# A change to a kernel

A Trainium2 kernel in raw Bass. Each change is traced through the code before it is run; then its result is given, and at the end why.

## The inputs

From the reference program:

~~~python
kernel_name = 'mk_adaln_d1_jaxref_r8_98c7db'
~~~

The reference program's inputs, by name, type and shape:

~~~text
L0_attn_x: float32 [4, 512, 128]
L0_attn_w_q: float32 [128, 128]
L0_attn_w_k: float32 [128, 128]
L0_attn_w_v: float32 [128, 128]
L0_attn_g_q: float32 [8]
L0_attn_g_k: float32 [8]
L0_attn_w_o: float32 [128, 128]
L0_attn_b_o: float32 [128]
L0_attn_gamma: float32 [128]
L0_attn_beta: float32 [128]
L0_ffn_Ws: float32 [128, 8]
L0_ffn_bs: float32 [8]
L0_ffn_Wg: float32 [8, 128, 344]
L0_ffn_Wu: float32 [8, 128, 344]
L0_ffn_Wd: float32 [8, 344, 128]
L0_c: float32 [4, 128]
L0_wmod: float32 [128, 768]
~~~

## The kernel

This version passes the check below. Parts that the changes do not touch are left out, as marked.

~~~python
from contextlib import ExitStack
import concourse.bass as bass
from concourse import mybir
ALU = mybir.AluOpType
ACT = mybir.ActivationFunctionType
AX_X = mybir.AxisListType.X
F32 = mybir.dt.float32
F32R = mybir.dt.float32r
I32 = mybir.dt.int32
U32 = mybir.dt.uint32
BF16 = mybir.dt.bfloat16
P = 128
HEADS = 16
QUADS = 4
LANES = 4
THRESHOLD = 0.27
SHARPNESS = 15.0
LN_EPS = 1e-5
NORM_EPS = 1e-12
RSQRT_MAGIC = 0x5F3759DF
def adaln_block(nc, x, w_q, w_k, w_v, g_q, g_k, w_o, b_o, gamma, beta, Ws, bs, Wg, Wu, Wd, c, wmod, out):
    B, T, D = x.shape
    HD = D // HEADS
    TT = T // P
    E, _, F = Wg.shape
    FC = -(-F // P)
    FLAST = F - (FC - 1) * P
    NT = B * TT
    TOP = 2
    NK = TOP * NT
    SLOTS = NK + E - 1
    GRING = 7
    AHEAD = GRING - 1
    STEPS = QUADS * TT
    GATE_STEP, TURN_STEP, OPERAND_STEPS = 9, 10, (12, 13, 14, 15)
    NG = 2 * HEADS
    PROJ = 3 * D + NG
    assert D == P and HD == 8 and T == TT * P and LANES * QUADS == HEADS and TT == 4
    ctx = ExitStack()
    with ctx:
        def sb(name, shape, dt=F32):
            return ctx.enter_context(nc.sbuf_tensor(name, shape, dt))
        def sem(name):
            return ctx.enter_context(nc.semaphore(name))
        tanh = sb("tanh", [P, 4, 2, T])
        wm = tanh[:, 0].rearrange("p a t -> p (a t)")[:, 0:6 * D]
        silub = tanh[:, 1].rearrange("p a t -> p (a t)")[:, 0:B * P].rearrange("p (b q) -> p b q", b=B)
        sg = tanh[:, 2, :, 0:F]
        hid = tanh[:, 3, :, 0:FC * P]
        ident = sb("ident", [P, P])
        ones = sb("ones", [P, 1])
        mhalf = sb("mhalf", [P, TT])
        tanh_bias = sb("tanh_bias", [P, 1])
        wproj = sb("wproj", [P, PROJ])
        wqk = wproj[:, 0:2 * D]
        wgate = wproj[:, 2 * D:2 * D + NG]
        wvp = wproj[:, 2 * D + NG:PROJ]
        wv = sb("wv", [P, D])
        head32 = sb("head32", [P, 32])
# ... lines 60 to 69 left out
        mod = sb("mod", [P, B, 6, D])
# ... lines 71 to 83 left out
        h2rows = nc.dram_tensor("h2rows", (NT * P, D), F32, kind="Internal").ap()
        yrows = nc.dram_tensor("yrows", ((NK + SLOTS) * P, D), F32, kind="Internal").ap()
# ... lines 86 to 94 left out
        proj = sb("proj", [P, TT, PROJ])
        sq = sb("sq", [P, TT, 2 * D])
        ss = sb("ss", [P, TT * NG])
        yr = sb("yr", [P, TT * NG])
        yt = sb("yt", [P, TT * NG])
        dots = sb("dots", [P, TT, NG])
        gt = sb("gt", [P, TT, NG])
# ... lines 102 to 105 left out
        QA = sb("QA", [P, QUADS, TT * P], F32R)
        KA = sb("KA", [P, QUADS, TT * P], F32R)
        GQT = sb("GQT", [P, TT * P])
# ... lines 109 to 131 left out
        before = sb("before", [P, NT + 1, E], BF16)
# ... lines 133 to 157 left out
        S = ctx.enter_context(nc.psum_tensor("S", [P, 2, 2, 512], F32))
        AV = ctx.enter_context(nc.psum_tensor("AV", [P, 512], F32))
        R = ctx.enter_context(nc.psum_tensor("R", [P, 3, 512], F32))
        s_c, s_wm, s_wqkv, s_small, s_bo = sem("s_c"), sem("s_wm"), sem("s_wqkv"), sem("s_small"), sem("s_bo")
        s_x = [sem(f"s_x{b}") for b in range(B)]
        s_wo = sem("s_wo")
        s_raw = [sem("s_raw0"), sem("s_raw1")]
        out_stored = sem("out_stored")
        ident_ready = sem("ident_ready")
        consts_ready = sem("consts_ready")
        silu_c_ready = sem("silu_c_ready")
        silu_b_ready = sem("silu_b_ready")
        mod_copied = sem("mod_copied")
        mod_ready = sem("mod_ready")
        spread_ready = sem("spread_ready")
        wgate_ready = sem("wgate_ready")
        wvp_ready = sem("wvp_ready")
        gab_ready = sem("gab_ready")
# ... lines 176 to 182 left out
        sq_ready = sem("sq_ready")
        rn_ready = sem("rn_ready")
# ... lines 185 to 187 left out
        dots_ready = sem("dots_ready")
# ... lines 189 to 193 left out
        ring_full = sem("ring_full")
        ring_free = sem("ring_free")
        ring_free_act = sem("ring_free_act")
# ... lines 197 to 229 left out
        TURNS = range(-3, SLOTS)
        def turn_parts(m):
            return 0 if m >= 0 else FC, FC + 1 if m + 3 < SLOTS else FC
        def turn_bank(m):
            k0, k1 = turn_parts(m)
            return (AV[:], R[:, 2])[m % 2][:, k0 * P:k1 * P].rearrange("p (k q) -> p k q", q=P)
# ... lines 236 to 238 left out
        NW = 2 * E
        block = ctx.enter_context(nc.Block())
        USE = {}
        order = []
        def use(*key):
            USE[key] = len(order)
            order.append(key)
        def by_scalar(key):
            return key[0] == "q" or (key[0] == "mod" and key[1:] != (0, 0))
        def freed(*key):
            mine = by_scalar(key)
            count = sum(1 for k in order[:USE[key] + 1] if by_scalar(k) == mine)
            return (ring_free_act if mine else ring_free), count
        def operand_uses(b, i):
            use("q", b, i)
            use("k", b, i)
        for b in range(B):
            use("mod", b, 0)
            use("mod", b, 1)
            if b == 0:
                use("h", 0)
                use("hn", 0)
        for tt in range(TT):
            use("qkv", 0, tt)
        use("qT", 0)
        use("kT", 0)
        for i in range(QUADS):
            operand_uses(0, i)
        for b in range(B):
            more = b + 1 < B
            if more:
                use("h", b + 1)
                use("hn", b + 1)
                use("qkv", b + 1, 0)
            if b >= 1:
                use("wo", b - 1)
            if more:
                for tt in range(1, TT):
                    use("qkv", b + 1, tt)
            use("gate", b)
            use("csum", b)
            if b >= 1:
                use("h2T", b - 1)
                use("logit", b - 1)
            if more:
                use("qT", b + 1)
                use("kT", b + 1)
                for i in range(QUADS):
                    operand_uses(b + 1, i)
# ... lines 288 to 291 left out
        def _(sp):
            sp.dma_start(wm[:], wmod).then_inc(s_wm, 16)
            sp.dma_start(xin[:, 0], xs[:, 0]).then_inc(s_x[0], 16)
            sp.dma_start(wqk[:, 0:D], w_q).then_inc(s_wqkv, 16)
# ... lines 296 to 306 left out
            for n in range(3 * E):
                if n >= 2:
                    sp.wait_ge(wlo, n - 1)
                if n < NW:
                    W = Wg if n < E else Wu
# ... lines 312 to 329 left out
        def _(pool):
            g = nc.gpsimd
            chain = [0]
            def link(ins):
                chain[0] += 1
                ins.then_inc(pool_chain, 1)
                pool.wait_ge(pool_chain, chain[0])
            link(g.memset(ident[:], 0.0))
            g.affine_select(out=ident[:], in_=ident[:], compare_op=ALU.not_equal, fill=1.0, base=0,
                            pattern=[[-1, P]], channel_multiplier=1).then_inc(ident_ready, 1)
            g.memset(mhalf[:], -0.5)
            g.memset(gvz[:], 0.0)
            g.memset(wraw[:], 0.0)
            g.memset(tanh_bias[:], -THRESHOLD * SHARPNESS)
            g.memset(ones[:], 1.0)
            g.memset(onesq[:], 1.0)
            g.memset(before[:, 0], 0.0)
            link(g.memset(tri[:], 1.0))
# ... lines 348 to 358 left out
            g.iota(iota8[:], [[1, E]], base=0, channel_multiplier=0,
                   allow_small_or_imprecise_dtypes=True).then_inc(consts_ready, 1)
            pool.wait_ge(s_wqkv, 48)
            g.tensor_copy(wvp.rearrange("p (j i d) -> p i j d", j=LANES, i=QUADS),
                          wv[:].rearrange("p (i j d) -> p i j d", i=QUADS, j=LANES)).then_inc(wvp_ready, 1)
            def power(dst, src, ready, n):
                pool.wait_ge(ready, n)
                return g.tensor_tensor(dst, src, mhalf[:], ALU.pow)
            def weights(n):
                pool.wait_ge(wsplit, n + 1)
                if n < NW:
                    hi, lo = ((wgh, wgl), (wuh, wul))[n // E]
                    e = n % E
                    g.tensor_tensor(lo[:, e], wraw[:, n % 2, 0:F], hi[:, e].bitcast(F32),
                                    ALU.subtract).then_inc(wlo, 1)
                else:
                    e = n - NW
                    g.tensor_tensor(wdl[:, e].rearrange("p k d -> p (k d)"), wraw[:, n % 2],
                                    wdh[:, e].rearrange("p k d -> p (k d)").bitcast(F32),
                                    ALU.subtract).then_inc(wlo, 1)
            def norm(b, which):
                power(rstd[:], ve[:], var_ready, 2 * b + which + 1).then_inc(rstd_ready, 1)
            def squares(b, half):
                t0, t1 = half * TT // 2, (half + 1) * TT // 2
                pool.wait_ge(*freed("qkv", b, t1 - 1))
                if b >= 1:
                    pool.wait_ge(rn_ready, b)
                g.tensor_tensor(sq[:, t0:t1], proj[:, t0:t1, 0:2 * D], proj[:, t0:t1, 0:2 * D],
                                ALU.mult).then_inc(sq_ready, 1)
            def unit_qk(b):
                pool.wait_ge(rn_ready, b + 1)
                q = proj[:, :, 0:2 * D].rearrange("p t (g d) -> p t g d", d=HD)
                g.tensor_tensor(q, q, yr[:].rearrange("p (t g) -> p t g", t=TT).unsqueeze(3).to_broadcast(
                    [P, TT, NG, HD]), ALU.mult).then_inc(qn_ready, 1)
            def gated(b):
                pool.wait_ge(gate_ready, b + 1)
                if b >= 1:
                    pool.wait_ge(ring_full, USE[("csum", b - 1)] + 1)
                    pool.wait_ge(gvz_ready, QUADS * b)
                for tt in range(TT):
                    gk = gate[:, tt, HEADS:NG].rearrange("p (i j) -> p j i", j=LANES)
                    last = g.tensor_tensor(gv[:, tt].rearrange("p (j i d) -> p j i d", j=LANES, d=HD),
                                           proj[:, tt, 2 * D + NG:PROJ].rearrange(
                                               "p (j i d) -> p j i d", j=LANES, d=HD),
                                           gk.unsqueeze(3).to_broadcast([P, LANES, QUADS, HD]), ALU.mult)
                last.then_inc(gv_ready, 1)
                for tt in range(TT):
                    gq = gate[:, tt, 0:HEADS].rearrange("p (i j) -> p j i", j=LANES)
                    last = g.tensor_copy(gqe[:, tt].rearrange("p (j i d) -> p j i d", j=LANES, d=HD),
                                         gq.unsqueeze(3).to_broadcast([P, LANES, QUADS, HD]))
                last.then_inc(gqe_ready, 1)
            def residual(b):
                if b >= 1:
                    pool.wait_ge(var2_ready, b)
                g.tensor_tensor(xb[:], xin[:, b], gab[:, b].unsqueeze(1).to_broadcast([P, TT, D]),
                                ALU.add).then_inc(xb_ready, 1)
            def store_h2(b):
                pool.wait_ge(h2_ready, b + 1)
                pool.dma_start(h2rows[TT * P * b:TT * P * (b + 1)].rearrange("(t p) d -> p t d", p=P),
                               h2[:]).then_inc(h2_stored, 16)
            def norm2(b):
                power(rstd2[:], ve2[:], var2_ready, b + 1).then_inc(rstd2_ready, 1)
            norm(0, 0)
            norm(0, 1)
            gated(0)
            norm(1, 0)
            norm(1, 1)
            for b in range(B):
                more = b + 1 < B
                n = 3 * E // B * b
                if b >= 1:
                    residual(b - 1)
                weights(n)
                if b >= 1:
# ... lines 433 to 461 left out
            def gather(j):
                if j >= GRING:
                    pool.wait_ge(turn_done, j - GRING + 1)
                pool.indirect_dma_start(xg[:, j % GRING], None, h2rows,
                                        bass.IndirectOffsetOnAxis(ap=gidx[:, j:j + 1], axis=0)
                                        ).then_inc(gathered[j % GRING], 16)
            for j in range(AHEAD):
                gather(j)
            for j in range(SLOTS):
# ... lines 471 to 473 left out
                pool.indirect_dma_start(yrows, bass.IndirectOffsetOnAxis(ap=sidx[:, j:j + 1], axis=0),
                                        yv[:, j % GRING], None).then_inc(scattered[j % GRING], 16)
        @block.scalar
        def _(act):
            a = nc.scalar
            with nc.allow_non_contiguous_dma(reason="small transposed and column loads"):
                act.dma_start(cT[:], c.rearrange("b d -> d b")).then_inc(s_c, 16)
                act.dma_start(gam[:], gamma.rearrange("(d a) -> d a", a=1)).then_inc(s_small, 16)
                act.dma_start(bet[:], beta.rearrange("(d a) -> d a", a=1)).then_inc(s_small, 16)
            act.dma_start(gqk[:, 0], g_q.partition_broadcast(P)).then_inc(s_small, 16)
            act.dma_start(gqk[:, 1], g_k.partition_broadcast(P)).then_inc(s_small, 16)
            act.dma_start(ws[:], Ws).then_inc(s_small, 16)
            act.dma_start(bsb[:], bs.partition_broadcast(P)).then_inc(s_small, 16)
            act.wait_ge(s_c, 16)
            a.activation(siluc[:], cT[:], ACT.Silu).then_inc(silu_c_ready, 1)
            def gates(b):
                act.wait_ge(dots_ready, b + 1)
                if b >= 1:
                    act.wait_ge(gate_ready, b)
                a.activation(gt[:], dots[:], ACT.Tanh, scale=0.5).then_inc(gt_ready, 1)
            def full(*key):
                act.wait_ge(ring_full, USE[key] + 1)
                return R[:, USE[key] % 3]
            def turned_qk(b):
                for a, name in enumerate(("qT", "kT")):
                    r = full(name, b)
                    if b >= 1:
                        act.wait_ge(ring_full, USE[("k", b - 1, QUADS - 1)] + 1)
                    if b == 0:
                        act.wait_ge(spread_ready, 1)
                    a_hi = qkT_hi[:, a]
                    nc.scalar.activation(a_hi, r[:], ACT.Copy).then_inc(hi_ready, 1)
            def operand(b, i):
                r = full("q", b, i)
                if b >= 1:
                    act.wait_ge(scores_ready, 2 * (STEPS * (b - 1) + TT * (i + 1)))
                a.activation(QA[:, i], r[:], ACT.Copy).then_inc(ring_free_act, 1)
            for b in range(B):
                for half in range(2):
                    if (b, half) != (0, 0):
                        r = full("mod", b, half)
                        a.activation(mod[:, b, 3 * half:3 * half + 3].rearrange("p a d -> p (a d)"),
                                     r[:, 0:3 * D], ACT.Copy).then_inc(ring_free_act, 1)
            gates(0)
            turned_qk(0)
            for i in range(QUADS):
                operand(0, i)
            act.wait_ge(consts_ready, 1)
            for b in range(B):
                more = b + 1 < B
                for s in range(STEPS):
                    for pr in range(2):
                        n = 2 * (STEPS * b + s) + pr
                        act.wait_ge(scores_ready, n + 1)
                        if n >= 4:
                            act.wait_ge(av_done, (n - 4) // 2 + 1)
                        a.activation(tanh[:, n % 4], S[:, pr], ACT.Tanh, bias=tanh_bias[:, 0:1],
                                     scale=SHARPNESS).then_inc(tanh_ready, 1)
                    if s == GATE_STEP and more:
                        gates(b + 1)
                    if s == TURN_STEP and more:
                        turned_qk(b + 1)
                    if s in OPERAND_STEPS and more:
                        operand(b + 1, OPERAND_STEPS.index(s))
            act.wait_ge(dl_ready, 1)
            a.activation(th[:], dl[:], ACT.Tanh, scale=0.5).then_inc(th_ready, 1)
            def turn_hi(m):
                k0, k1 = turn_parts(m)
                act.wait_ge(turn_done, m + 4)
                a.activation(turned_hi[:, m % 3, k0:k1], turn_bank(m), ACT.Copy).then_inc(turned_hi_ready, 1)
            turn_hi(-3)
            turn_hi(-2)
            for j in range(SLOTS + 1):
                if j < SLOTS:
                    act.wait_ge(gu_ready, j + 1)
                    if j >= 2:
                        act.wait_ge(hid_ready, j - 1)
                    a.activation(sg[:, j % 2], S[:, j % 2, 0, 0:F], ACT.Silu).then_inc(silu_ready, 1)
                turn_hi(j - 1)
            for b in range(B):
                act.wait_ge(y_loaded[b], 16 * TOP)
                for tt in range(TT):
                    n = TT * b + tt
# ... lines 557 to 559 left out
        def _(dve):
            v = nc.vector
            chain = [0]
            def link(ins):
                chain[0] += 1
                ins.then_inc(dve_chain, 1)
                dve.wait_ge(dve_chain, chain[0])
            def full(*key):
                dve.wait_ge(ring_full, USE[key] + 1)
                return R[:, USE[key] % 3]
            dve.wait_ge(ident_ready, 1)
# ... lines 571 to 579 left out
            dve.wait_ge(silu_c_ready, 1)
            v.tensor_copy(silub, siluc[:].unsqueeze(2).to_broadcast([P, B, P])).then_inc(silu_b_ready, 1)
            dve.wait_ge(s_wqkv, 48)
            dve.wait_ge(s_small, 96)
# ... lines 584 to 586 left out
            v.tensor_reduce(wgate, sq[:, 0].rearrange("p (g d) -> p g d", d=HD), AX_X, ALU.add
                            ).then_inc(wgate_ready, 1)
            def mod_first():
                r = full("mod", 0, 0)
                v.tensor_copy(mod[:, 0, 0], r[:, 0:D])
                v.tensor_copy(mod[:, 0, 2], r[:, 2 * D:3 * D])
                v.tensor_scalar(mod[:, 0, 1], r[:, D:2 * D], 1.0, None, ALU.add).then_inc(ring_free, 1)
                dve.wait_ge(ring_free, 1)
            def mod_scales():
                dve.wait_ge(*freed("mod", B - 1, 1))
                v.tensor_scalar(mod[:, 1:B, 1], mod[:, 1:B, 1], 1.0, None, ALU.add)
                link(v.tensor_scalar(mod[:, :, 4], mod[:, :, 4], 1.0, None, ALU.add))
            def mod_gates(half):
                m = mod[:, :, 3 * half + 2]
                if half == 1:
                    dve.wait_ge(mod_ready, 1)
                v.tensor_scalar(h2[:], m, 0.0, 0.5, ALU.is_ge, ALU.subtract)
                link(v.scalar_tensor_tensor(h2T[:], m, -1.0, m, ALU.mult, ALU.max))
                link(v.tensor_scalar(h2T[:], h2T[:], 0.25, 2.0, ALU.max, ALU.mult))
                v.tensor_tensor(m, h2[:], h2T[:], ALU.mult).then_inc(mod_ready, 1)
            def stats(src, st, mv, ve, var_sem):
                for tt in range(TT):
                    last = v.bn_stats(st[:, tt], src[:, tt])
                link(last)
                for tt in range(TT):
                    last = v.bn_aggr(mv[:, tt], st[:, tt])
                link(last)
                v.tensor_scalar(ve[:], mv[:, :, 1], LN_EPS, None, ALU.add).then_inc(var_sem, 1)
            def normalize(dst, src, mv, rstd, ready, n):
                dve.wait_ge(ready, n)
                for tt in range(TT):
                    last = v.tensor_scalar(dst[:, tt], src[:, tt], mv[:, tt, 0:1], rstd[:, tt:tt + 1],
                                           ALU.subtract, ALU.mult)
                return last
            def prep_norms(b):
                dve.wait_ge(s_x[b], 16)
                stats(xin[:, b], st, mv, ve, var_ready)
                if b == 0:
                    mod_first()
                else:
                    dve.wait_ge(ring_full, USE[("hn", b - 1)] + 1)
                for tt in range(TT):
                    last = v.scalar_tensor_tensor(hh[:, tt], xin[:, b, tt], mv[:, tt, 0:1], mod[:, b, 1],
                                                  ALU.subtract, ALU.mult)
                link(last)
                dve.wait_ge(rstd_ready, 2 * b + 1)
                for tt in range(TT):
                    last = v.scalar_tensor_tensor(hh[:, tt], hh[:, tt], rstd[:, tt:tt + 1], mod[:, b, 0],
                                                  ALU.mult, ALU.add)
                link(last)
                stats(hh, st, mv, ve, var_ready)
                normalize(hn, hh, mv, rstd, rstd_ready, 2 * b + 2).then_inc(hn_ready, 1)
            def prep_xT(b):
                r = full("h", b)
                if b >= 1:
                    dve.wait_ge(ring_full, USE[("qkv", b - 1, TT - 1)] + 1)
                v.tensor_copy(hT.rearrange("p t d -> p (t d)"), r[:]).then_inc(ring_free, 1)
                r = full("hn", b)
                v.tensor_scalar(xnT.rearrange("p t d -> p (t d)"), r[:], gam[:, 0:1], bet[:, 0:1], ALU.mult,
                                ALU.add).then_inc(ring_free, 1)
            def prep_qkv(b, tt):
                if b >= 1:
                    dve.wait_ge(gv_ready, b)
                    dve.wait_ge(ring_full, USE[("kT", b - 1)] + 1)
                r = full("qkv", b, tt)
                v.tensor_copy(proj[:, tt], r[:, 0:PROJ]).then_inc(ring_free, 1)
            def prep_rn(b):
                if b >= 1:
                    dve.wait_ge(sq_ready, 2 * b)
                link(v.tensor_reduce(ss[:], sq[:].rearrange("p t (g d) -> p (t g) d", d=HD), AX_X, ALU.add))
                link(v.tensor_scalar(ss[:], ss[:], NORM_EPS * NORM_EPS, None, ALU.max))
                link(v.tensor_scalar(yt[:].bitcast(I32), ss[:].bitcast(I32), 1, None, ALU.arith_shift_right))
                if b >= 2:
                    dve.wait_ge(qn_ready, b - 1)
                link(v.tensor_scalar(yr[:].bitcast(I32), yt[:].bitcast(I32), -1.0, float(RSQRT_MAGIC),
                                     ALU.mult, ALU.add))
                for it in range(3):
                    link(v.tensor_tensor(yt[:], yr[:], yr[:], ALU.mult))
                    link(v.tensor_tensor(yt[:], yt[:], ss[:], ALU.mult))
                    link(v.tensor_scalar(yt[:], yt[:], -0.5, 1.5, ALU.mult, ALU.add))
                    last = v.tensor_tensor(yr[:], yr[:], yt[:], ALU.mult)
                    if it < 2:
                        link(last)
                last.then_inc(rn_ready, 1)
                dve.wait_ge(rn_ready, b + 1)
            def prep_dots(b):
                if b >= 1:
                    dve.wait_ge(gt_ready, b)
                v.tensor_tensor(dots[:], proj[:, :, 2 * D:2 * D + NG], yr[:].rearrange("p (t g) -> p t g", t=TT),
                                ALU.mult).then_inc(dots_ready, 1)
            def prep_lo(b):
                for a, name in enumerate(("qT", "kT")):
                    dve.wait_ge(hi_ready, 2 * b + a + 1)
                    r = full(name, b)
                    v.tensor_tensor(qkT_lo[:, a], r[:], qkT_hi[:, a].bitcast(F32), ALU.subtract
                                    ).then_inc(ring_free, 1)
            def value_operand(b, i):
                dve.wait_ge(gv_ready, b + 1)
                if b >= 1:
                    dve.wait_ge(av_done, STEPS * (b - 1) + TT * (i + 1))
                v.tensor_copy(gvz[:, :, i, :, HD * i:HD * (i + 1)],
                              gv[:].rearrange("p t (j i d) -> p t j i d", j=LANES, d=HD)[:, :, :, i]
                              ).then_inc(gvz_ready, 1)
            def prep_gates(b):
                dve.wait_ge(gt_ready, b + 1)
                if b >= 1:
                    dve.wait_ge(gqe_ready, b)
                v.tensor_scalar(gate[:, :, 0:HEADS], gt[:, :, 0:HEADS], 0.375, 0.625, ALU.mult, ALU.add)
                v.tensor_scalar(gate[:, :, HEADS:NG], gt[:, :, HEADS:NG], 0.1875, 0.3125, ALU.mult, ALU.add
                                ).then_inc(gate_ready, 1)
            def prep_gqt(b):
                r = full("gate", b)
                v.tensor_copy(GQT[:], r[:]).then_inc(ring_free, 1)
                r = full("csum", b)
                v.tensor_copy(Cs[:], r[:, 0:1]).then_inc(ring_free, 1)
            def prep_operands(b, i):
                if b >= 1:
                    dve.wait_ge(scores_ready, 2 * (STEPS * (b - 1) + TT * (i + 1)))
                r = full("k", b, i)
                v.tensor_copy(KA[:, i], r[:]).then_inc(ring_free, 1)
            def fuse(b):
                dve.wait_ge(av_done, STEPS * (b + 1))
                if b >= 1:
                    dve.wait_ge(ring_full, USE[("wo", b - 1)] + 1)
                dve.wait_ge(*freed("csum", b))
                v.scalar_tensor_tensor(fT[:], AV[:], Cs[:, 0:1], GQT[:], ALU.add, ALU.mult).then_inc(fused_ready, 1)
            def post_x1(b):
                r = full("wo", b)
                dve.wait_ge(xb_ready, b + 1)
                v.tensor_tensor(x1[:, b], r[:].rearrange("p (t d) -> p t d", t=TT),
                                mod[:, b, 2].unsqueeze(1).to_broadcast([P, TT, D]), ALU.mult).then_inc(ring_free, 1)
                dve.wait_ge(*freed("wo", b))
                link(v.tensor_tensor(x1[:, b], x1[:, b], xb[:], ALU.add))
                stats(x1[:, b], st2, mv2, ve2, var2_ready)
            def post_center(b):
                if b >= 1:
                    dve.wait_ge(ring_full, USE[("h2T", b - 1)] + 1)
                    dve.wait_ge(h2_stored, 16 * b)
                for tt in range(TT):
                    last = v.scalar_tensor_tensor(h2[:, tt], x1[:, b, tt], mv2[:, tt, 0:1], mod[:, b, 4],
                                                  ALU.subtract, ALU.mult)
                link(last)
            def post_norm(b):
                dve.wait_ge(rstd2_ready, b + 1)
                for tt in range(TT):
                    last = v.scalar_tensor_tensor(h2[:, tt], h2[:, tt], rstd2[:, tt:tt + 1], mod[:, b, 3],
                                                  ALU.mult, ALU.add)
                last.then_inc(h2_ready, 1)
            def post_h2(b):
                r = full("h2T", b)
                if b >= 1:
                    dve.wait_ge(ring_full, USE[("logit", b - 1)] + 1)
                v.tensor_copy(h2T[:].rearrange("p t d -> p (t d)"), r[:]).then_inc(ring_free, 1)
            def post_logit(b):
                r = full("logit", b)
                v.tensor_tensor(lg[:, TT * b:TT * (b + 1)], r[:, 0:TT * E].rearrange("p (t e) -> p t e", e=E),
                                bsb[:].unsqueeze(1).to_broadcast([P, TT, E]), ALU.add).then_inc(ring_free, 1)
                dve.wait_ge(*freed("logit", b))
            def choose(b):
                n0, n1 = TT * b, TT * (b + 1)
# ... lines 747 to 760 left out
            def weights(n):
                dve.wait_ge(s_raw[n % 2], raw_count(n))
                if n < NW:
                    hi = (wgh, wuh)[n // E]
                    v.tensor_copy(hi[:, n % E], wraw[:, n % 2, 0:F]).then_inc(wsplit, 1)
                else:
                    v.tensor_copy(wdh[:, n - NW].rearrange("p k d -> p (k d)"), wraw[:, n % 2]).then_inc(wsplit, 1)
            def raw_count(n):
                return 16 * sum(1 if m < NW else 2 for m in range(n % 2, n + 1, 2))
            prep_norms(0)
            prep_xT(0)
            mod_scales()
            for tt in range(TT):
                prep_qkv(0, tt)
            for tt in range(TT):
                if tt % 2 == 0:
                    dve.wait_ge(*freed("qkv", 0, tt + 1))
                last = v.tensor_tensor(sq[:, tt], proj[:, tt, 0:2 * D], proj[:, tt, 0:2 * D], ALU.mult)
            link(last)
            prep_rn(0)
            q = proj[:, :, 0:2 * D].rearrange("p t (g d) -> p t g d", d=HD)
            prep_dots(0)
            v.tensor_tensor(q, q, yr[:].rearrange("p (t g) -> p t g", t=TT).unsqueeze(3).to_broadcast(
                [P, TT, NG, HD]), ALU.mult).then_inc(qn_ready, 1)
            prep_gates(0)
            prep_lo(0)
            for i in range(QUADS):
                prep_operands(0, i)
            for i in range(QUADS):
                value_operand(0, i)
            prep_norms(1)
            dve.wait_ge(consts_ready, 1)
            for b in range(B):
                more = b + 1 < B
                n = 3 * E // B * b
                if b >= 1:
                    fuse(b - 1)
# ... lines 798 to 801 left out
                if more:
                    prep_qkv(b + 1, 0)
                weights(n)
                if b >= 1:
                    post_x1(b - 1)
                else:
                    mod_gates(0)
                    mod_gates(1)
                    dve.wait_ge(mod_ready, 2)
                if more:
                    prep_qkv(b + 1, 1)
                if b >= 1:
                    post_center(b - 1)
                if more:
                    prep_qkv(b + 1, 2)
                if b >= 1:
                    post_norm(b - 1)
                if more:
                    prep_qkv(b + 1, 3)
                weights(n + 1)
                prep_gqt(b)
                if b >= 1:
                    post_h2(b - 1)
                    post_logit(b - 1)
                weights(n + 2)
                if more:
                    dve.wait_ge(sq_ready, 2 * (b + 1))
                    prep_rn(b + 1)
                    prep_dots(b + 1)
                if b >= 1:
                    choose(b - 1)
                if more:
                    prep_gates(b + 1)
# ... lines 835 to 855 left out
            choose(B - 1)
            dve.wait_ge(*freed("logit", B - 1))
            link(v.memset(hid[:, :, F:FC * P], 0.0))
            v.tensor_tensor(dl[:], top[:, :, 0], top[:, :, 1], ALU.subtract).then_inc(dl_ready, 1)
# ... lines 860 to 893 left out
            link(v.tensor_reduce(eotf[:], eotc[:], AX_X, ALU.add))
            v.tensor_scalar(eot[:], eotf[:], float(E - 1), None, ALU.min).then_inc(idx_ready, 1)
            dve.wait_ge(inv_ready, 1)
            got = R[:, 1, 0:3 * SLOTS].rearrange("p (a j) -> p a j", a=3)
# ... lines 898 to 908 left out
            def turn_lo(m):
                k0, k1 = turn_parts(m)
                dve.wait_ge(turned_hi_ready, m + 4)
                v.tensor_tensor(turned_lo[:, m % 3, k0:k1], turn_bank(m),
                                turned_hi[:, m % 3, k0:k1].bitcast(F32), ALU.subtract).then_inc(turned_lo_ready, 1)
# ... lines 914 to 941 left out
        def _(pe):
            mm = nc.tensor.matmul
            def claim(*key):
                n = USE[key]
                if n >= 3:
                    pe.wait_ge(*freed(*order[n - 3]))
                return R[:, n % 3]
            pe.wait_ge(silu_b_ready, 1)
            pe.wait_ge(s_wm, 16)
            def transposes(key, src):
                r = claim(*key)
                for tt in range(TT):
                    last = nc.tensor.transpose(r[:, tt * P:(tt + 1) * P], src(tt), ident[:])
                last.then_inc(ring_full, 1)
            def prep_x(b):
                pe.wait_ge(hn_ready, b + 1)
                transposes(("h", b), lambda tt: hh[:, tt])
                transposes(("hn", b), lambda tt: hn[:, tt])
            def prep_qkv(b, tt):
                r = claim("qkv", b, tt)
                pe.wait_ge(*freed("hn", b))
                mm(r[:, 0:2 * D + NG], xnT[:, tt], wproj[:, 0:2 * D + NG], start=True, stop=True)
                mm(r[:, 2 * D + NG:PROJ], hT[:, tt], wvp, start=True, stop=True).then_inc(ring_full, 1)
            def prep_gate(b):
                pe.wait_ge(gqe_ready, b + 1)
                transposes(("gate", b), lambda tt: gqe[:, tt])
                r = claim("csum", b)
                for tt in range(TT):
                    last = mm(r[:, 0:1], gv[:, tt], ones[:], start=tt == 0, stop=tt == TT - 1)
                last.then_inc(ring_full, 1)
            def turn_qk(b):
                pe.wait_ge(qn_ready, b + 1)
                transposes(("qT", b), lambda tt: proj[:, tt, 0:D])
                transposes(("kT", b), lambda tt: proj[:, tt, D:2 * D])
            def prep_operand(b, i):
                rows = slice(32 * i, 32 * i + 32)
                pe.wait_ge(*freed("kT", b))
                for name, a in (("q", 0), ("k", 1)):
                    r = claim(name, b, i)
                    mm(r[:], spread[rows, 2 * a], qkT_hi[rows, a], start=True, stop=False)
                    mm(r[:], spread[rows, 2 * a + 1], qkT_lo[rows, a], start=False, stop=True
                       ).then_inc(ring_full, 1)
            def scores(b, s):
                i, kt = s // TT, s % TT
                if kt == 0:
                    pe.wait_ge(*freed("q", b, i))
                    pe.wait_ge(*freed("k", b, i))
                for pr in range(2):
                    n = 2 * (STEPS * b + s) + pr
                    if n >= 2:
                        pe.wait_ge(tanh_ready, n - 1)
                    for u in range(2):
                        r0 = 32 * (2 * pr + u)
                        last = mm(S[:, pr, u], KA[r0:r0 + 32, i, kt * P:(kt + 1) * P], QA[r0:r0 + 32, i, :],
                                  start=True, stop=True)
                    last.then_inc(scores_ready, 1)
            def values(b, s):
                i, kt = s // TT, s % TT
                if s == 0 and b >= 1:
                    pe.wait_ge(fused_ready, b)
                if kt == 0:
                    pe.wait_ge(gvz_ready, QUADS * b + i + 1)
                for lane in range(LANES):
                    n = 2 * (STEPS * b + s) + lane // 2
                    pe.wait_ge(tanh_ready, n + 1)
                    last = mm(AV[32 * lane:32 * lane + 32, :], gvz[:, kt, i, lane], tanh[:, n % 4, lane % 2],
                              start=s == 0, stop=s == STEPS - 1)
                last.then_inc(av_done, 1)
            def post(b, part):
                if part == 0:
                    pe.wait_ge(fused_ready, b + 1)
                    r = claim("wo", b)
                    for tt in range(TT):
                        last = mm(r[:, tt * P:(tt + 1) * P], fT[:, tt * P:(tt + 1) * P], wo[:], start=True, stop=True)
                    last.then_inc(ring_full, 1)
                elif part == 1:
                    pe.wait_ge(h2_ready, b + 1)
                    transposes(("h2T", b), lambda tt: h2[:, tt])
                else:
                    r = claim("logit", b)
                    pe.wait_ge(*freed("h2T", b))
                    for tt in range(TT):
                        last = mm(r[:, tt * E:(tt + 1) * E], h2T[:, tt], ws[:], start=True, stop=True)
                    last.then_inc(ring_full, 1)
            for b in range(B):
                for half in range(2):
                    r = claim("mod", b, half)
                    mm(r[:, 0:3 * D], silub[:, b], wm[:, 3 * half * D:3 * (half + 1) * D], start=True,
                       stop=True).then_inc(ring_full, 1)
                if b == 0:
                    pe.wait_ge(ident_ready, 1)
                    prep_x(0)
            pe.wait_ge(wvp_ready, 1)
            pe.wait_ge(wgate_ready, 1)
            for tt in range(TT):
                prep_qkv(0, tt)
            pe.wait_ge(consts_ready, 1)
            turn_qk(0)
            for i in range(QUADS):
                prep_operand(0, i)
            for b in range(B):
                more = b + 1 < B
                for s in range(STEPS):
                    scores(b, s)
                    if s > 0:
                        values(b, s - 1)
                    elif b > 0:
                        values(b - 1, STEPS - 1)
                    if s == 0 and more:
                        prep_x(b + 1)
                    if s == 2 and b >= 1:
                        pe.wait_ge(s_wo, 16 * HEADS)
                        post(b - 1, 0)
                    if s in (1, 2, 3, 4) and more:
                        prep_qkv(b + 1, s - 1)
                    if s == 5:
                        prep_gate(b)
                    if s in (6, 7) and b >= 1:
                        post(b - 1, s - 5)
                    if more and s == TURN_STEP:
                        turn_qk(b + 1)
                    if more and s in OPERAND_STEPS:
                        prep_operand(b + 1, OPERAND_STEPS.index(s))
            values(B - 1, STEPS - 1)
# ... lines 1066 to 1070 left out
            mm(rank, tri[:], pick[:].rearrange("p n e -> p (n e)"), start=False, stop=True)
            mm(R[:, 0, NT * E:NT * E + E], onesq[:], before[:, NT], start=True, stop=True).then_inc(rank_ready, 1)
            for n in range(NK):
                pe.wait_ge(onehot_ready, n + 1)
# ... lines 1075 to 1079 left out
            def expert(j):
                return nc.tensor.value_load(eot[0:1, j:j + 1], min_val=0, max_val=E - 1)
            def up(j, e):
# ... lines 1083 to 1085 left out
                G, U = S[:, j % 2, 0, 0:F], S[:, j % 2, 1, 0:F]
                hi, lo = turned_hi[:, j % 3, FC], turned_lo[:, j % 3, FC]
                def w(t):
                    return t[:, bass.ds(e, 1)].rearrange("p a f -> p (a f)")
# ... lines 1090 to 1093 left out
                mm(G, lo, w(wgh), start=False, stop=True)
                mm(U, lo, w(wuh), start=False, stop=True).then_inc(gu_ready, 1)
            def turn(m):
                if m >= -1:
                    pe.wait_ge(turned_lo_ready, m + 2)
                if m >= 0:
                    pe.wait_ge(hid_ready, m + 1)
                if m + 3 < SLOTS:
                    pe.wait_ge(gathered[(m + 3) % GRING], 16 * ((m + 3) // GRING + 1))
                k0, k1 = turn_parts(m)
                for k in range(k0, k1):
                    src = hid[:, m % 2, k * P:(k + 1) * P] if k < FC else xg[:, (m + 3) % GRING]
                    last = nc.tensor.transpose(turn_bank(m)[:, k - k0], src, ident[:])
                last.then_inc(turn_done, 1)
# ... lines 1108 to 1112 left out
                def w(t, k, rows):
                    return t[0:rows, bass.ds(e, 1), k].rearrange("p a d -> p (a d)")
# ... lines 1115 to 1132 left out
_INS = ["x", "w_q", "w_k", "w_v", "g_q", "g_k", "w_o", "b_o", "gamma", "beta"]
_FFN = ["Ws", "bs", "Wg", "Wu", "Wd"]
def kernel(**inputs):
# ... lines 1136 to 1141 left out
    for name in names:
        a = np.ascontiguousarray(inputs[name])
        arrays[f"in_{name}"] = a
        args.append(nc.dram_tensor(f"in_{name}", a.shape, mybir.dt.from_np(a.dtype), kind="ExternalInput").ap())
    out = nc.dram_tensor("out_x", arrays["in_L0_attn_x"].shape, F32, kind="ExternalOutput").ap()
# ... lines 1147 to 1150 left out
~~~

## The check

Each version is built for the chip and then run in the instruction-level simulator with its race detector on. The run must end, and the outputs must be finite and agree with the reference within bounds. A version can fail by a data race, a semaphore race, a deadlock, NaN or inf, wrong values, a read of memory that it has not written, or a refusal by the build. The simulator fills memory that was never written with NaN and refuses most reads of bytes that still belong to an earlier tile.

## Change 1, to the kernel above

~~~diff
--- before.py
+++ after.py
@@ -33,6 +33,10 @@
     AHEAD = GRING - 1
     STEPS = QUADS * TT
     GATE_STEP, TURN_STEP, OPERAND_STEPS = 9, 10, (12, 13, 14, 15)
+    HEAT_FIRST = 20
+    HEAT_STEPS = (9, 11, 15)
+    FIRST_STEPS = (1, 4, 8)
+    MODS_FIRST = 4
     NG = 2 * HEADS
     PROJ = 3 * D + NG
     assert D == P and HD == 8 and T == TT * P and LANES * QUADS == HEADS and TT == 4
@@ -50,6 +54,7 @@
         ident = sb("ident", [P, P])
         ones = sb("ones", [P, 1])
         mhalf = sb("mhalf", [P, TT])
+        warm = sb("warm", [P, 512], BF16)
         tanh_bias = sb("tanh_bias", [P, 1])
         wproj = sb("wproj", [P, PROJ])
         wqk = wproj[:, 0:2 * D]
@@ -165,6 +170,7 @@
         out_stored = sem("out_stored")
         ident_ready = sem("ident_ready")
         consts_ready = sem("consts_ready")
+        warm_ready = sem("warm_ready")
         silu_c_ready = sem("silu_c_ready")
         silu_b_ready = sem("silu_b_ready")
         mod_copied = sem("mod_copied")
@@ -244,7 +250,7 @@
             USE[key] = len(order)
             order.append(key)
         def by_scalar(key):
-            return key[0] == "q" or (key[0] == "mod" and key[1:] != (0, 0))
+            return key[0] == "q" or key[0:2] == ("qkv", 0) or (key[0] == "mod" and key[1:] != (0, 0))
         def freed(*key):
             mine = by_scalar(key)
             count = sum(1 for k in order[:USE[key] + 1] if by_scalar(k) == mine)
@@ -252,31 +258,35 @@
         def operand_uses(b, i):
             use("q", b, i)
             use("k", b, i)
-        for b in range(B):
-            use("mod", b, 0)
-            use("mod", b, 1)
-            if b == 0:
+        for n in range(2 * B):
+            use("mod", n // 2, n % 2)
+            if n == MODS_FIRST - 1:
                 use("h", 0)
                 use("hn", 0)
         for tt in range(TT):
             use("qkv", 0, tt)
         use("qT", 0)
         use("kT", 0)
-        for i in range(QUADS):
-            operand_uses(0, i)
+        operand_uses(0, 0)
         for b in range(B):
             more = b + 1 < B
             if more:
                 use("h", b + 1)
                 use("hn", b + 1)
                 use("qkv", b + 1, 0)
+            if b == 0:
+                operand_uses(0, 1)
             if b >= 1:
                 use("wo", b - 1)
             if more:
                 for tt in range(1, TT):
                     use("qkv", b + 1, tt)
+            if b == 0:
+                operand_uses(0, 2)
             use("gate", b)
             use("csum", b)
+            if b == 0:
+                operand_uses(0, 3)
             if b >= 1:
                 use("h2T", b - 1)
                 use("logit", b - 1)
@@ -338,6 +348,7 @@
             g.affine_select(out=ident[:], in_=ident[:], compare_op=ALU.not_equal, fill=1.0, base=0,
                             pattern=[[-1, P]], channel_multiplier=1).then_inc(ident_ready, 1)
             g.memset(mhalf[:], -0.5)
+            g.memset(warm[:], 1.0).then_inc(warm_ready, 1)
             g.memset(gvz[:], 0.0)
             g.memset(wraw[:], 0.0)
             g.memset(tanh_bias[:], -THRESHOLD * SHARPNESS)
@@ -420,9 +431,9 @@
                 power(rstd2[:], ve2[:], var2_ready, b + 1).then_inc(rstd2_ready, 1)
             norm(0, 0)
             norm(0, 1)
-            gated(0)
             norm(1, 0)
             norm(1, 1)
+            gated(0)
             for b in range(B):
                 more = b + 1 < B
                 n = 3 * E // B * b
@@ -484,6 +495,8 @@
             act.dma_start(gqk[:, 1], g_k.partition_broadcast(P)).then_inc(s_small, 16)
             act.dma_start(ws[:], Ws).then_inc(s_small, 16)
             act.dma_start(bsb[:], bs.partition_broadcast(P)).then_inc(s_small, 16)
+            act.wait_ge(warm_ready, 1)
+            a.activation(gt[:, 0, 0:1], warm[:, 0:1], ACT.Silu)
             act.wait_ge(s_c, 16)
             a.activation(siluc[:], cT[:], ACT.Silu).then_inc(silu_c_ready, 1)
             def gates(b):
@@ -512,12 +525,19 @@
                 for half in range(2):
                     if (b, half) != (0, 0):
                         r = full("mod", b, half)
-                        a.activation(mod[:, b, 3 * half:3 * half + 3].rearrange("p a d -> p (a d)"),
-                                     r[:, 0:3 * D], ACT.Copy).then_inc(ring_free_act, 1)
+                        for n in range(3):
+                            last = a.activation(mod[:, b, 3 * half + n], r[:, n * D:(n + 1) * D], ACT.Copy,
+                                                bias=1.0 if n == 1 else 0.0)
+                        last.then_inc(ring_free_act, 1)
+            for tt in range(TT):
+                if tt == 0:
+                    act.wait_ge(wgate_ready, 1)
+                r = full("qkv", 0, tt)
+                a.activation(sq[:, tt], r[:, 0:2 * D], ACT.Square).then_inc(sq_ready, 1)
+                a.activation(proj[:, tt], r[:, 0:PROJ], ACT.Copy).then_inc(ring_free_act, 1)
             gates(0)
             turned_qk(0)
-            for i in range(QUADS):
-                operand(0, i)
+            operand(0, 0)
             act.wait_ge(consts_ready, 1)
             for b in range(B):
                 more = b + 1 < B
@@ -529,6 +549,8 @@
                             act.wait_ge(av_done, (n - 4) // 2 + 1)
                         a.activation(tanh[:, n % 4], S[:, pr], ACT.Tanh, bias=tanh_bias[:, 0:1],
                                      scale=SHARPNESS).then_inc(tanh_ready, 1)
+                    if b == 0 and s in FIRST_STEPS:
+                        operand(0, 1 + FIRST_STEPS.index(s))
                     if s == GATE_STEP and more:
                         gates(b + 1)
                     if s == TURN_STEP and more:
@@ -592,12 +614,9 @@
                 v.tensor_copy(mod[:, 0, 2], r[:, 2 * D:3 * D])
                 v.tensor_scalar(mod[:, 0, 1], r[:, D:2 * D], 1.0, None, ALU.add).then_inc(ring_free, 1)
                 dve.wait_ge(ring_free, 1)
-            def mod_scales():
-                dve.wait_ge(*freed("mod", B - 1, 1))
-                v.tensor_scalar(mod[:, 1:B, 1], mod[:, 1:B, 1], 1.0, None, ALU.add)
-                link(v.tensor_scalar(mod[:, :, 4], mod[:, :, 4], 1.0, None, ALU.add))
             def mod_gates(half):
                 m = mod[:, :, 3 * half + 2]
+                dve.wait_ge(*freed("mod", B - 1, 1))
                 if half == 1:
                     dve.wait_ge(mod_ready, 1)
                 v.tensor_scalar(h2[:], m, 0.0, 0.5, ALU.is_ge, ALU.subtract)
@@ -625,6 +644,7 @@
                     mod_first()
                 else:
                     dve.wait_ge(ring_full, USE[("hn", b - 1)] + 1)
+                    dve.wait_ge(*freed("mod", b, 0))
                 for tt in range(TT):
                     last = v.scalar_tensor_tensor(hh[:, tt], xin[:, b, tt], mv[:, tt, 0:1], mod[:, b, 1],
                                                   ALU.subtract, ALU.mult)
@@ -651,20 +671,19 @@
                 r = full("qkv", b, tt)
                 v.tensor_copy(proj[:, tt], r[:, 0:PROJ]).then_inc(ring_free, 1)
             def prep_rn(b):
-                if b >= 1:
-                    dve.wait_ge(sq_ready, 2 * b)
+                dve.wait_ge(sq_ready, TT + 2 * b)
                 link(v.tensor_reduce(ss[:], sq[:].rearrange("p t (g d) -> p (t g) d", d=HD), AX_X, ALU.add))
                 link(v.tensor_scalar(ss[:], ss[:], NORM_EPS * NORM_EPS, None, ALU.max))
                 link(v.tensor_scalar(yt[:].bitcast(I32), ss[:].bitcast(I32), 1, None, ALU.arith_shift_right))
                 if b >= 2:
                     dve.wait_ge(qn_ready, b - 1)
-                link(v.tensor_scalar(yr[:].bitcast(I32), yt[:].bitcast(I32), -1.0, float(RSQRT_MAGIC),
-                                     ALU.mult, ALU.add))
+                v.tensor_scalar(yr[:].bitcast(I32), yt[:].bitcast(I32), -1.0, float(RSQRT_MAGIC),
+                                ALU.mult, ALU.add)
+                link(v.tensor_scalar(ss[:], ss[:], -0.5, None, ALU.mult))
                 for it in range(3):
                     link(v.tensor_tensor(yt[:], yr[:], yr[:], ALU.mult))
                     link(v.tensor_tensor(yt[:], yt[:], ss[:], ALU.mult))
-                    link(v.tensor_scalar(yt[:], yt[:], -0.5, 1.5, ALU.mult, ALU.add))
-                    last = v.tensor_tensor(yr[:], yr[:], yt[:], ALU.mult)
+                    last = v.scalar_tensor_tensor(yr[:], yt[:], 1.5, yr[:], ALU.add, ALU.mult)
                     if it < 2:
                         link(last)
                 last.then_inc(rn_ready, 1)
@@ -769,14 +788,7 @@
                 return 16 * sum(1 if m < NW else 2 for m in range(n % 2, n + 1, 2))
             prep_norms(0)
             prep_xT(0)
-            mod_scales()
-            for tt in range(TT):
-                prep_qkv(0, tt)
-            for tt in range(TT):
-                if tt % 2 == 0:
-                    dve.wait_ge(*freed("qkv", 0, tt + 1))
-                last = v.tensor_tensor(sq[:, tt], proj[:, tt, 0:2 * D], proj[:, tt, 0:2 * D], ALU.mult)
-            link(last)
+            prep_norms(1)
             prep_rn(0)
             q = proj[:, :, 0:2 * D].rearrange("p t (g d) -> p t g d", d=HD)
             prep_dots(0)
@@ -784,11 +796,9 @@
                 [P, TT, NG, HD]), ALU.mult).then_inc(qn_ready, 1)
             prep_gates(0)
             prep_lo(0)
-            for i in range(QUADS):
-                prep_operands(0, i)
+            prep_operands(0, 0)
             for i in range(QUADS):
                 value_operand(0, i)
-            prep_norms(1)
             dve.wait_ge(consts_ready, 1)
             for b in range(B):
                 more = b + 1 < B
@@ -805,6 +815,7 @@
                 if b >= 1:
                     post_x1(b - 1)
                 else:
+                    prep_operands(0, 1)
                     mod_gates(0)
                     mod_gates(1)
                     dve.wait_ge(mod_ready, 2)
@@ -819,13 +830,16 @@
                 if more:
                     prep_qkv(b + 1, 3)
                 weights(n + 1)
+                if b == 0:
+                    prep_operands(0, 2)
                 prep_gqt(b)
+                if b == 0:
+                    prep_operands(0, 3)
                 if b >= 1:
                     post_h2(b - 1)
                     post_logit(b - 1)
                 weights(n + 2)
                 if more:
-                    dve.wait_ge(sq_ready, 2 * (b + 1))
                     prep_rn(b + 1)
                     prep_dots(b + 1)
                 if b >= 1:
@@ -990,6 +1004,8 @@
                     n = 2 * (STEPS * b + s) + pr
                     if n >= 2:
                         pe.wait_ge(tanh_ready, n - 1)
+                    if pr == 0 and (s in HEAT_STEPS or b == B - 1 or (b == 0 and s in (6, 7))):
+                        heat(S[:, 0, 0], 1)
                     for u in range(2):
                         r0 = 32 * (2 * pr + u)
                         last = mm(S[:, pr, u], KA[r0:r0 + 32, i, kt * P:(kt + 1) * P], QA[r0:r0 + 32, i, :],
@@ -1023,12 +1039,15 @@
                     for tt in range(TT):
                         last = mm(r[:, tt * E:(tt + 1) * E], h2T[:, tt], ws[:], start=True, stop=True)
                     last.then_inc(ring_full, 1)
-            for b in range(B):
-                for half in range(2):
-                    r = claim("mod", b, half)
-                    mm(r[:, 0:3 * D], silub[:, b], wm[:, 3 * half * D:3 * (half + 1) * D], start=True,
-                       stop=True).then_inc(ring_full, 1)
-                if b == 0:
+            def heat(to, count):
+                for _ in range(count):
+                    mm(to, warm[:, 0:P], warm[:], start=True, stop=True)
+            for n in range(2 * B):
+                b, half = n // 2, n % 2
+                r = claim("mod", b, half)
+                mm(r[:, 0:3 * D], silub[:, b], wm[:, 3 * half * D:3 * (half + 1) * D], start=True,
+                   stop=True).then_inc(ring_full, 1)
+                if n == MODS_FIRST - 1:
                     pe.wait_ge(ident_ready, 1)
                     prep_x(0)
             pe.wait_ge(wvp_ready, 1)
@@ -1036,9 +1055,10 @@
             for tt in range(TT):
                 prep_qkv(0, tt)
             pe.wait_ge(consts_ready, 1)
+            heat(AV[:], HEAT_FIRST)
             turn_qk(0)
-            for i in range(QUADS):
-                prep_operand(0, i)
+            heat(AV[:], 6)
+            prep_operand(0, 0)
             for b in range(B):
                 more = b + 1 < B
                 for s in range(STEPS):
@@ -1054,8 +1074,12 @@
                         post(b - 1, 0)
                     if s in (1, 2, 3, 4) and more:
                         prep_qkv(b + 1, s - 1)
+                    if b == 0 and s in FIRST_STEPS[:2]:
+                        prep_operand(0, 1 + FIRST_STEPS.index(s))
                     if s == 5:
                         prep_gate(b)
+                    if b == 0 and s == FIRST_STEPS[2]:
+                        prep_operand(0, 3)
                     if s in (6, 7) and b >= 1:
                         post(b - 1, s - 5)
                     if more and s == TURN_STEP:
~~~

### Trace

1. The hunks, in order.
   - New constants: `HEAT_FIRST`, `HEAT_STEPS`, `FIRST_STEPS`, `MODS_FIRST`.
   - New SBUF tensor `warm` (BF16, 1024 bytes per partition) and new semaphore `warm_ready`.
   - `by_scalar` also takes ("qkv", 0, tt). The ring order puts four "mod" uses before "h"/"hn" and spreads operands 1 to 3 of batch 0 through the loop.
   - Pool fills `warm`; `gated(0)` moves after both batch 1 norms.
   - ACT: a Silu into `gt[:, 0, 0:1]`; "mod" copied in three pieces with a bias; Square into `sq` and Copy into `proj` for batch 0; operands spread.
   - DVE: `mod_scales` removed; waits added in `mod_gates` and `prep_norms`; `prep_rn` waits `TT + 2 * b` and uses a shorter iteration; batch 0 `prep_qkv` and squares removed; `prep_norms(1)` and the operands moved.
   - PE: `heat` into S and AV; the "mod" loop and operands reordered.

2. Does the ring order still match on every engine? Around loop step b=0 the order runs h1, hn1, qkv10, q01, k01, qkv11, qkv12, qkv13, q02, k02, gate, csum, q03, k03, qT1, kT1. PE issues h1/hn1 at s=0, qkv10 and then operand 1 at s=1, qkv11..13 at s=2..4, operand 2 at s=4, gate/csum at s=5, operand 3 at s=8, qT1/kT1 at s=10. DVE frees qkv10, k01, qkv11..13, k02, gate, csum, k03. ACT frees the mods, qkv 0, q00, then q01, q02, q03 after s=1, 4, 8. The printed orders agree.

3. Can the spread operands deadlock? qkv12 at s=3 needs q01 freed, which ACT does after the tanh of s=1; those scores are already issued. csum at s=5 needs q02, freed after the tanh of s=4. `scores(0, 4)` needs q01 and k01, both produced at s=1; DVE reaches k01 after `weights(0)`. k03 at s=8 needs the gate use freed, which `prep_gqt(0)` does before `prep_operands(0, 3)`. No cycle appears in the printed lines.

4. The first claims: mod11 waits for mod00 (DVE), h0 for mod01 and hn0 for mod10 (both ACT). DVE has run `mod_first` before hh is made, and PE reaches `prep_x(0)` at n=3. These progress. 2B must exceed 3 for this, which the existing `norm(1, 0)` also supposes.

5. Is `mod` scaled exactly once? The old lines added 1.0 to row 1 for b>=1 and to row 4 for all b. The new `bias=1.0 if n == 1` gives index 3*half+1, so rows 1 and 4; batch 0 row 1 still comes from `mod_first`. `prep_norms(1)` waits `freed("mod", b, 0)`, and `mod_gates` waits for the last mod. The counts cover them.

6. Is `prep_norms(1)` early enough and safe? It rewrites hh and hn after `ring_full` for ("hn", 0), so both transposes have finished. Its `rstd_ready` values 3 and 4 come from norms that Pool now runs before `gated(0)`, so Pool does not block on `gate_ready` first. This closes.

7. Who orders `warm` before PE's `heat`? PE first waits `silu_b_ready`, which DVE raises after `silu_c_ready`, which ACT raises after `act.wait_ge(warm_ready, 1)`. The chain closes it. `heat` into S[:, 0, 0] comes after `pe.wait_ge(tanh_ready, n - 1)`, which covers the reader of that half at n-2. AV is heated before its first `values`, whose `start=s == 0` overwrites; the Trainium skill's PSUM page has a first matmul clear the `has_written` bits of its bank and quadrants and overwrite the elements it writes. Matmuls also complete in program order.

8. `sq_ready` now has two producers. ACT raises it to 4; Pool's `squares(1, ...)` waits `rn_ready` 1, which DVE reaches only after its wait for 4. So 4 then 6 then 8 are unambiguous in the printed lines. The first Square waits `wgate_ready`, so the earlier use of sq[:, 0] is over.

9. The Newton step: ss becomes -0.5*ss, yt = yr*yr*ss, yr = (yt + 1.5)*yr. This is the old formula. The seed reads yt, so scaling ss beside it does no harm.

10. Who orders ACT's new `proj` write before DVE reads it? The removed block had DVE write proj itself and wait `*freed("qkv", 0, tt + 1)`. The new ACT body for tt=3 is Square with `.then_inc(sq_ready, 1)`, then `a.activation(proj[:, tt], r[:, 0:PROJ], ACT.Copy).then_inc(ring_free_act, 1)`. So `sq_ready` reaches 4 at completion of the Square, before the Copy into proj[:, 3] has finished or even begun.

11. DVE follows `dve.wait_ge(sq_ready, TT + 2 * b)` = 4 with its own linked arithmetic, then `prep_dots(0)`. There `if b >= 1` skips the only wait, and the op reads `proj[:, :, 2 * D:2 * D + NG]`, including tt=3. Then `v.tensor_tensor(q, q, yr...)` reads and rewrites proj[:, 3, 0:2 * D].

12. Could another wait cover it? `prep_norms(1)`, just before, waits for ("hn", 0) full, `freed("mod", 1, 0)` and `rstd_ready`; none counts a qkv release. `rn_ready` and the `link` chain are DVE's own. The next wait tied to ACT progress is `gt_ready` in `prep_gates(0)`, after both accesses. PE's release waits order PE, not DVE. For tt=0..2 the Copy precedes the next Square on ACT's strict FIFO queue, so the count of 4 covers them; tt=3 has no such follower.

13. How likely is harm in time? The Copy of one row block probably ends during the roughly thirteen DVE operations of `prep_rn(0)`, so values might be right. The ordering is still absent: the engines are independent and meet only through semaphores, as the Trainium skill's architecture page says.

14. Remaining consumers: Pool's `gated(0)` follows `gate_ready`, hence `gt_ready`, which ACT raises after the Copy; PE's `turn_qk(0)` follows `qn_ready`. ACT's throwaway write to gt is ordered before the full write in `gates(0)`: that waits `dots_ready`, which DVE raises after its wait for `silu_c_ready`, and ACT raises `silu_c_ready` on the Silu after the throwaway write.

15. The ring, heat and semaphore counts close. The one open place is proj[:, 3]: ACT's Copy against DVE's `prep_dots(0)` and in-place multiply, on every schedule without an ordering edge. The race detector is expected to report it as a data race.

Verdict before the run: it fails with a data race (chance of passing: 7 in 100).

### Result

The version failed with a data race.

~~~text
RaceCondition: Single-core race (core 0)
READ(proj) without proper synchronization with prior op WRITE(proj) which is Activation instruction #38, but this READ is only synchronized with Activation instructions through #37.
Prior Instruction I-700 : ACT Activation out=[dt.float32@proj_set+1248:[[1664, 128], [1, 416]]] in=[dt.float32@R_set+512:[[1536, 128], [1, 416]], 0, 1, 0] func=ActivationFunctionType.Copy  update:S[ring_free_act]++1
[cut]
~~~

## Trying a fix

Steps 10 to 12 found it: Activation #38 is the Copy of tt=3, since offset 1248 is 3 * 416, while `sq_ready` at 4 covers only the Square, #37. The wait must count its `ring_free_act` increment before `prep_dots(0)` reads `proj`.

~~~diff
--- before.py
+++ after.py
@@ -690,4 +690,6 @@
                 dve.wait_ge(rn_ready, b + 1)
             def prep_dots(b):
+                if b == 0:
+                    dve.wait_ge(*freed("qkv", 0, TT - 1))
                 if b >= 1:
                     dve.wait_ge(gt_ready, b)
~~~

The count from `freed` is that of the Copy into `proj[:, 3]`, so the dots, the in-place multiply and later readers are ordered. ACT reaches that Copy without needing `dots_ready`, so no cycle arises, and later `ring_free_act` increments follow the counted ones. The remaining risk is a second fault, in the reordered operands or in left-out lines, that this race hid; the printed counts and orders look sound. Chance of passing: 79 in 100.

The patched version passed the check.

The pass confirms that a DVE wait on the last Copy's release, placed before the dots, removes the reported race; the patched version was not run on a chip. The patch cures the fault, and `prep_rn(0)` can still overlap the Copy. The cause's "must count" its `ring_free_act` increment is too strong: issuing each Copy before its Square, with `sq_ready` still on the Square, would order DVE too. The release `ring_free_act` would then have to be raised only after the Square, which reads the same bank of `R`; left on the Copy it would let PE overwrite that bank too early.

## Why change 1 failed

The deciding rule, that engines synchronize only through semaphores, is in the Trainium skill's architecture page. Before the change DVE copied `proj` itself and waited `*freed("qkv", 0, tt + 1)`. A chip could read stale `proj[:, 3]`, though the DVE operations of `prep_rn(0)` may hide it; not run.

The trace in hindsight. The forecast of a data race was right. Steps 10 and 11 decided it.

Step 2 is false in "ACT frees the mods": `by_scalar` excludes ("mod", 0, 0), which DVE frees, as step 4 has it.

Step 15's "The one open place" is too narrow. In the failing version `qn_ready` did not follow the last Copy, and the claims of qT and kT wait only for qkv tt=1 and tt=2, so PE's transposes of `proj[:, 3]` lacked that order too. Step 14 missed this. In the patched version the new wait stands before the multiply that raises `qn_ready`, and so closes it. The pass supports the other closings in simulation.

To carry over. When a producer moves to another engine and its body writes two buffers with two semaphores, check for each consumer that its waits, directly or through a chain of other engines' waits, count an increment on the instruction that writes the buffer it reads or, where that is a compute instruction, on a later compute instruction or drain of that engine, above all for the last trip, which may have no later increment to cover it.
